# A change to a kernel

A Trainium2 kernel in raw Bass. Each change is traced through the code before it is run; then its result is given, and at the end why.

## The inputs

From the reference program:

~~~python
kernel_name = 'mk_adaln_attn_ffn_d2_seqx_r8_f1a274'
~~~

The reference program's inputs, by name, type and shape:

~~~text
x: float32 [4, 256, 256]
fside_BxSxS_0: float32 [4, 256, 256]
cond_512: float32 [4, 64]
L0_cond_w: float32 [256]
L0_cond_u: float32 [256]
L0_attn_Wq: float32 [256, 256]
L0_attn_Wk: float32 [256, 256]
L0_attn_Wv: float32 [256, 256]
L0_attn_Wo: float32 [256, 256]
L0_cond2_w: float32 [256]
L0_cond2_u: float32 [256]
L0_ffn_w1: float32 [1024, 256]
L0_ffn_g1: float32 [256]
L0_ffn_w2: float32 [1024, 256]
L0_ffn_g2: float32 [256]
L0_ffn_w3: float32 [256, 1024]
L0_ffn_g3: float32 [1024]
L1_cond_w: float32 [256]
L1_cond_u: float32 [256]
L1_attn_in_proj_w: float32 [1344, 256]
L1_attn_conv_w: float32 [768, 4]
L1_attn_conv_b: float32 [768]
L1_attn_dt_bias: float32 [64]
L1_attn_A_log: float32 [64]
L1_attn_D: float32 [64]
L1_attn_norm_w: float32 [512]
L1_attn_out_proj_w: float32 [256, 512]
L1_cond2_w: float32 [256]
L1_cond2_u: float32 [256]
L1_ffn_w_gate: float32 [8, 256]
L1_ffn_w1: float32 [8, 704, 256]
L1_ffn_w2: float32 [8, 256, 704]
L1_ffn_w3: float32 [8, 704, 256]
~~~

## The kernel

This version passes the check below. Parts that the changes do not touch are left out, as marked.

~~~python
import concourse.bass as bass
from concourse import mybir
from contextlib import ExitStack
from math import exp
P = 128
B, T, D = 4, 256, 256
N = B * T
CT = D // P
NT = N // P
HALF = 512
NCH = N // HALF
NH, HD = 16, 16
# ... lines 13 to 42 left out
def build(nc, a, arow, ypair, out):
# ... lines 44 to 50 left out
    with ExitStack() as ctx:
# ... lines 52 to 58 left out
        K = 1024
# ... lines 60 to 64 left out
        R = sb("R", [P, 4, NCH, CT * HALF])
# ... lines 66 to 110 left out
        sums = [arena[:, w:w + K] for w in range(8 * K, 12 * K, K)]
# ... lines 112 to 117 left out
        qT, kT = [by_half(13), R[:, 0].rearrange("p c (a n) -> p c a n", a=CT)], by_half(15)
# ... lines 119 to 123 left out
        pt_mid = [R[:, 3, c] for c in range(NCH)]
# ... lines 125 to 149 left out
        sg = R[:, 0:2].rearrange("p m c n -> p (m c n)").rearrange("p (i n) -> p i n", i=NT)
# ... lines 151 to 159 left out
        xw = [w.rearrange("p (c n) -> p c n", c=NC) for w in
              (arena[:, 16 * K + 512:18 * K + 512], R[:, 2].rearrange("p c n -> p (c n)"))]
# ... lines 162 to 168 left out
        ddt = arena[:, 25 * K:27 * K].rearrange("p (c i h) -> p c i h", c=NC, i=NT)
        ut = arena[:, 27 * K + 512:28 * K]
        vt = arena[:, 28 * K:28 * K + 512]
        t1 = arena[:, 28 * K + 512:28 * K + 768]
        rsb, btok, gm = pair(28 * K + 768, P), pair(29 * K, P), pair(29 * K + 256, Q)
        diag = ekvq[:, 0:XT * P].rearrange("p (k n) -> p k n", k=XT)
        anegb = sb("anegb", [P, SH])
        def placed(name, words, shape, dt):
            return nc.alloc_sbuf_tensor_at(name, shape, dt, offset=arena_at + 4 * words)
        ring = arena[:, 0:RING * EW].rearrange("p (r n) -> p r n", r=RING)
        o = RING * EW
        rows = inproj[:].rearrange("p a n -> p (a n)")[:, 512:512 + NT * D].rearrange("p (i n) -> p i n", i=NT)
        xtok = A[:].rearrange("p a n -> p (a n)").rearrange("p (i n) -> p i n", i=NT)
        xin = arena[:, o:o + XR * D].rearrange("p (r n) -> p r n", r=XR)
        o += XR * D
        xbT = [arena[:, o + 256 * i:o + 256 * (i + 1)].rearrange("p (k n) -> p k n", k=CT) for i in range(2)]
        o += 512
        sl = [arena[:, o + 768 * i:o + 768 * (i + 1)] for i in range(2)]
        o += 2 * 768
        yb = [arena[:, o + 256 * i:o + 256 * (i + 1)] for i in range(YB)]
        o += 256 * YB
        assert o <= 30 * K
        hb = [R[:, 0].rearrange("p c n -> p (c n)")[:, 768 * i:768 * (i + 1)] for i in range(2)]
        spent_gate = R[:, 1].rearrange("p c n -> p (c n)")
        posoh = spent_gate[:, 0:512].bitcast(BF).rearrange("p (s i n) -> p s i n", s=2, i=NT)
        tokv = spent_gate[:, 512:512 + NT * 2 * NU].bitcast(BF).rearrange("p (s i h v b) -> p s i h v b", s=2, i=NT, h=2, v=2)
        y01 = arena[:, 0:2 * NT * D].rearrange("p (s i n) -> p s i n", s=2, i=NT)
        yw = arena[:, 2 * NT * D:3 * NT * D].rearrange("p (i n) -> p i n", i=NT)
        uiota = sb("uiota", [P, NU])
        within_of = sb("within_of", [P, 2, FETCHES])
        again = sb("again", [P, 2 * NE])
        iop = sb("iop", [P, UNIT])
        pcol = sb("pcol", [P, 1])
        padrow = sb("padrow", [P, BLK])
        tcol = sb("tcol", [P, 2, NT])
        ub = sb("ub", [P, P], BF)
        oneb = sb("oneb", [P, P], BF)
        lg = sb("lg", [P, NT, NE])
        top = dmats[1][:, 512:512 + NT * NE].rearrange("p (i e) -> p i e", i=NT)
        tix = sb("tix", [P, NT, NE], U32)
        tixf = dmats[1][:, 576:576 + NT * NE].rearrange("p (i e) -> p i e", i=NT)
        oh = dmats[1][:, 384:384 + 2 * NT * NE].rearrange("p (s i e) -> p s i e", s=2, i=NT)
        mb = sb("mb", [P, NT, NE], BF)
        pick = dmats[1][:, 640:640 + 2 * NT * NE].rearrange("p (s i e) -> p s i e", s=2, i=NT)
        pick2 = dmats[1][:, 768:768 + 4 * NT * NE].rearrange("p (i l e) -> p i l e", i=2 * NT, l=2)
        rnk = sb("rnk", [P, 2, NT])
        pos = sb("pos", [P, 2, NT])
        quo = sb("quo", [P, 2, NT])
        unit = sb("unit", [P, 2 * NT])
        fromtab = sb("fromtab", [P, 2 * NT, 2])
        delta = sb("delta", [P, NT])
        wt = sb("wt", [P, 2, NT])
        here = dmats[0][:, 0:2 * NT * NU].rearrange("p (i u) -> p i u", i=2 * NT)
        nunit = sb("nunit", [P, NE])
        fullodd, cum, etab = (sb(n, [P, 2, NE]) for n in ("fullodd", "cum", "etab"))
        ble = dmats[1][:, 0:FETCHES * 2 * NE].rearrange("p (b l e) -> p b l e", b=FETCHES, l=2)
        tabf = sb("tabf", [P, FETCHES])
        tabu = sb("tabu", [P, FETCHES], U32)
        tab = sb("tab", [P, FETCHES], U32)
        idf = sb("idf", [P, BLK])
        spare = sb("spare", [P, BLK])
        oid = sb("oid", [P, BLK], U32)
        gid = sb("gid", [P, BLK], U32)
        PS = ctx.enter_context(nc.psum_tensor("PS", [P, 8, HALF], F))
        PSB = PS[:, :, :].rearrange("p b n -> p (b n)")
        def bank(i, n=HALF):
            return PS[:, i, 0:n]
        ld = {k: sem("ld_" + k) for k in ("x", "f", "const", "small", "ffn", "attn", "ssd", "gb", "route")}
        ld_ring = [sem(f"ld_ring{i}") for i in range(RING)]
        ld_xin = [sem(f"ld_xin{i}") for i in range(XR)]
        ld_dn = [sem(f"ld_dn{i}") for i in range(RING)]
        ld_y = [sem(f"ld_y{i}") for i in range(4)]
        st_row = sem("st_row")
        st_y = sem("st_y")
        st_out = sem("st_out")
        NAMES = """dve_self act_self pool_self pe_cond act_cond dve_fmin act_euk dve_fc dve_den act_guess dve_R dve_scan
            act_wabs act_ek pe_wsum dve_winv act_tanh dve_tern act_exw act_atanh dve_ln act_sg dve_A pe_q pe_k pe_v
            act_q dve_k dve_v pe_sc dve_max act_exp pe_pt act_pt pe_z dve_zn pe_wo dve_x pe_at act_atok dve_xq pe_h
            act_sw dve_h act_ss3 pool_z3 dve_scale3 act_y3 dve_hq pe_hqt pe_o act_o pe_ot pe_gate act_gate pe_xbc
            act_cv dve_cv act_xc pe_dt dve_dtx act_sp2 dve_dt pe_tok dve_tok pool_stp pe_seg act_seg pool_m pe_yd
# ... lines 249 to 255 stand in the diff
            def done(ins, name=own):
                count[name] = count.get(name, 0) + 1
                ins.then_inc(S[name], 1)
                eng.wait_ge(S[name], count[name])
            return done
        def rows_of(s, q):
            return ypair[N * s + 2 * P * q:N * s + 2 * P * (q + 1), :].rearrange("(i p) n -> p i n", p=P)
        block = ctx.enter_context(nc.Block())
        @block.sync
        def _(sp):
            def load(dst, src, group):
                sp.dma_start(dst, src).then_inc(ld[group], 16)
            load(fT, a["fT"], "f")
            load(wu[:], a["wu"], "small")
            load(condT[:], a["condT"], "small")
            load(ones[:], a["ones"], "small")
            load(notfirst[:], a["notfirst"], "small")
            load(xT[:], a["xT"], "x")
            for w, n in enumerate(("w1T", "w2T", "w3T")):
                load(R[:, 1 + w].rearrange("p c n -> p (c n)"), a[n], "ffn")
            for n, m in (("ident", ident), ("negmask", negmaskf), ("ugt", ugt), ("tri", tri),
                         ("step", step), ("iota", iota)):
                load(m[:], a[n], "const")
            load(wqkv, a["wqkv"], "attn")
            load(wo, a["wo"], "attn")
            load(hmask[:], a["hmask"], "attn")
            for n, m in (("inproj", inproj), ("outproj", outproj), ("convw", convw), ("convb", convb), ("dtb", dtb),
                         ("alog", alog), ("dskip", dskip), ("normw", normw), ("wgate", wgate), ("gtf", gtf), ("lef", lef),
                         ("cmask", cmask)):
                load(m[:], a[n], "ssd")
            for n, m in (("uiota", uiota), ("within_of", within_of), ("again", again), ("iop", iop), ("pcol", pcol),
# ... lines 287 to 292 stand in the diff
            for c in range(2):
                sp.wait_ge(S["act_atok"], c + 1)
                sp.dma_start(arow[512 * c:512 * (c + 1), :].rearrange("(i p) n -> p i n", p=P), rows[:, 4 * c:4 * c + 4, :])\
                    .then_inc(st_row, 16)
            sp.wait_ge(S["pe_op"], NT)
            sp.wait_ge(S["dve_tab"], 1)
            for n in range(FETCHES):
                r = n % RING
                if n >= RING:
                    sp.wait_ge(S["pe_y"], STEP_OF[n - RING] + 1)
                if n == 1:
                    sp.wait_ge(ld_xin[0], 16)
                e = sp.value_load(tab[0:1, n:n + 1], min_val=0, max_val=NE - 1)
                we = a["moe"][bass.ds(e, 1), :, :].rearrange("e p n -> (e p) n")
                sp.dma_start(ring[:, r, 0:CT * UPW], we[:, 0:CT * UPW]).then_inc(ld_ring[r], 16)
                sp.dma_start(ring[:, r, CT * UPW:EW], we[:, CT * UPW:EW]).then_inc(ld_dn[r], 16)
            sp.wait_ge(st_y, 16 * BLK)
            for q in range(4):
                sp.dma_start(y01[:, 0, 2 * q:2 * q + 2, :], rows_of(0, q)).then_inc(ld_y[q], 16)
            for i in range(0, NT, 2):
                sp.wait_ge(S["dve_out"], i // 2 + 1)
                sp.dma_start(out[P * i:P * (i + 2), :].rearrange("(i p) n -> p i n", p=P), xtok[:, i:i + 2, :])\
                    .then_inc(st_out, 16)
            sp.wait_ge(st_out, 16 * NT // 2)
        @block.gpsimd
        def _(pool):
            done = chained(pool, "pool_self")
            pool.memset(vv[:, :, :, HD:VW], 0.0).then_inc(S["pool_pad"], 1)
            done(pool.memset(half[:], 0.5))
            done(pool.memset(mhalf[:], -0.5))
            pool.wait_ge(ld["gb"], 32)
            pool.wait_ge(ld["const"], 6 * 16)
            for ct in range(CT):
                for l in range(2):
                    last = pool.tensor_scalar(diagg[:, ct, l, :], ident[:], gcol[:, ct, l:l + 1], None, ALU.mult)
            last.then_inc(S["pool_diag"], 1)
            def roots(c):
                t = slice(4 * c, 4 * c + 4)
                pool.wait_ge(S["dve_msq"], c + 1)
                pool.tensor_tensor(root[:, t], msq[:, t], half[:].broadcast_to([P, 4]), ALU.pow).then_inc(S["pool_root"], 1)
                done(pool.tensor_tensor(rms1[:, t], msq[:, t], mhalf[:].broadcast_to([P, 4]), ALU.pow))
            def out_scales(c):
                t, four = slice(4 * c, 4 * c + 4), [P, 4, 2]
                pool.wait_ge(S["dve_den"], 8 + c + 1)
                done(pool.tensor_tensor(oscale[:, t, :], den[:, t, :], rms1[:, t].unsqueeze(2).broadcast_to(four), ALU.mult))
                pool.tensor_tensor(oscale[:, t, :], oscale[:, t, :], wat[:, 0:2].unsqueeze(1).broadcast_to(four), ALU.mult)\
                    .then_inc(S["pool_osc"], 1)
            def weighted(i):
                pool.wait_ge(S["dve_h"], 2 * i + 2)
                if i >= 4:
                    pool.wait_ge(S["act_y3"], i - 3)
                pool.tensor_tensor(z3[i % 4], hh[i % 2], gb, ALU.mult).then_inc(S["pool_z3"], 1)
            def roots3(p):
                t = slice(2 * p, 2 * p + 2)
                pool.wait_ge(S["act_ss3"], 2 * p + 2)
                done(pool.tensor_scalar(msq3[:, t], ss3[:, t], 1.0 / H, 1e-8, ALU.mult, ALU.add))
                pool.tensor_tensor(root3[:, t], msq3[:, t], half[:].broadcast_to([P, 2]), ALU.pow).then_inc(S["pool_root"], 1)
                done(pool.tensor_tensor(rms3[:, t], msq3[:, t], mhalf[:].broadcast_to([P, 2]), ALU.pow))
                done(pool.tensor_scalar(rms3[:, t], rms3[:, t], wat[:, 2:3], None, ALU.mult))
            def out_scales3(p):
# ... lines 353 to 358 stand in the diff
            out_scales(1)
            for i in range(NT):
                weighted(i)
                if i >= 2 and i % 2 == 0:
                    roots3(i // 2 - 1)
                if i >= 3 and i % 2:
                    out_scales3(i // 2 - 1)
            roots3(NT // 2 - 1)
            out_scales3(NT // 2 - 1)
            def steps(i):
                if i >= 2:
                    pool.wait_ge(S["pe_seg"], 4 * (i - 1))
                pool.tensor_tensor(stp[i % 2], dA[:, i, :].unsqueeze(2).broadcast_to([P, SH, Q]),
                                   step[:].unsqueeze(1).broadcast_to([P, SH, Q]), ALU.mult).then_inc(S["pool_stp"], 1)
            def masked_decay(i, half):
                pool.wait_ge(S["act_seg"], 4 * i + 2 * half + 2)
                pool.wait_ge(S["dve_tok"], i + 1)
                part = lm[i % 2][:, 32 * half:32 * half + 32, :]
                pool.tensor_tensor(part, part, gm[i % 2].unsqueeze(1).broadcast_to([P, 32, Q]), ALU.mult).then_inc(S["pool_m"], 1)
            pool.wait_ge(ld["ssd"], 12 * 16)
            for k in range(XT):
                last = pool.tensor_scalar(diag[:, k, :], ident[:], dskip[:, k:k + 1], None, ALU.mult)
            last.then_inc(S["pool_diag"], 1)
            pool.wait_ge(S["dve_dt"], 1)
            steps(0)
            pool.wait_ge(S["pe_gate"], NT)
            steps(1)
            masked_decay(0, 0)
            masked_decay(0, 1)
            for i in range(NT - 1):
                if i + 2 < NT:
                    steps(i + 2)
                masked_decay(i + 1, 0)
                masked_decay(i + 1, 1)
            def gather(s):
                b = STEPS[s][1]
                if s >= XR:
                    pool.wait_ge(S["pe_xbt"], s - XR + 1)
                pool.indirect_dma_start(xin[:, s % XR, :], None, arow,
                                        bass.IndirectOffsetOnAxis(ap=gid[:, b:b + 1], axis=0)).then_inc(ld_xin[s % XR], 16)
            pool.wait_ge(st_row, 32)
            pool.wait_ge(S["dve_gid"], 1)
            for s in range(XR):
                gather(s)
            for s in range(BLK):
                b = STEPS[s][1]
                pool.wait_ge(S["act_y"], s + 1)
                pool.indirect_dma_start(ypair, bass.IndirectOffsetOnAxis(ap=oid[:, b:b + 1], axis=0),
                                        yb[s % YB], None).then_inc(st_y, 16)
                if s + XR < BLK:
                    gather(s + XR)
        @block.scalar
        def _(act):
            done = chained(act, "act_self")
            sc = nc.scalar
            LN_EXP = "natural_log_exp_and_others"
            sc.preload_act_table(ACT.Sigmoid)
            act.wait_ge(S["pe_cond"], 1)
            sc.activation(tf[:], bank(7, B), ACT.Sigmoid).then_inc(S["act_cond"], 1)
            sc.preload_act_table_set(LN_EXP)
            act.wait_ge(ld["small"], 64)
            done(sc.activation(ew[:], wu[:, :, 0, :], ACT.Exp))
            sc.activation(ew[:], ew[:], ACT.Exp, scale=-1.0).then_inc(S["act_exw"], 1)
            def decay(i):
                m, c = divmod(i, 2)
                act.wait_ge(S["dve_dec"], 1)
                if i >= 2:
                    act.wait_ge(S["dve_scan"], 2 * (i - 1))
                for n in range(4):
                    ct, b = divmod(n, 2)
                    sc.activation(dmats[i % 2][:, n * T:(n + 1) * T], notfirst[:], ACT.Copy,
                                  scale=dec[:, m, ct, 2 * c + b:2 * c + b + 1]).then_inc(S["act_decay"], 1)
            def scaled_inputs(i, w):
                m, c = divmod(i, 2)
                src, dst, name = ((ek, ekq, "act_ekq"), (ekv, ekvq, "act_ekvq"))[w]
                act.wait_ge(S["dve_dec"], 2)
                act.wait_ge(S["act_ek"], c + 1)
                if w:
                    act.wait_ge(S["dve_fc"], min(c, i) + 1)
                if i:
                    act.wait_ge(S["dve_scan"], 2 * i - 1 + w)
                for n in range(4):
                    ct, b = divmod(n, 2)
# ... lines 442 to 451 left out
            def bonus(i):
                m, c = divmod(i, 2)
                if i:
                    act.wait_ge(S["dve_num"], i)
                for ct in range(CT):
                    cols = slice(ct * HALF, (ct + 1) * HALF)
                    sc.activation(sums[0][:, cols], fT[:, c, cols], ACT.Exp, bias=wu[:, m, 1, ct:ct + 1])\
                        .then_inc(S["act_euk"], 1)
            def reciprocal_guess(i):
                db, df = sums[3], sums[2]
                act.wait_ge(S["dve_den"], i + 1)
                done(sc.activation(db, df, ACT.Relu, bias=tiny[:, 0:1]))
                done(sc.activation(db, db, ACT.Ln, bias=tiny[:, 1:2]))
                sc.activation(db, db, ACT.Exp, scale=-1.0).then_inc(S["act_guess"], 1)
# ... lines 466 to 469 left out
            for w in range(3):
                done(sc.activation(A[:].rearrange("p a n -> p (a n)"), R[:, 1 + w].rearrange("p c n -> p (c n)"), ACT.Abs,
# ... lines 472 to 481 left out
            for w in range(3):
                wv = R[:, 1 + w].rearrange("p c n -> p (c n)")
# ... lines 484 to 546 left out
            for c in range(2):
                act.wait_ge(S["dve_A"], 3 + c)
                sc.activation(sqf[c], A[:, :, c * HALF:(c + 1) * HALF], ACT.Square).then_inc(S["act_sq"], 1)
            def silu(i):
                act.wait_ge(S["pool_osc"], i // 4 + 1)
# ... lines 552 to 565 left out
            def out_rows(i):
                act.wait_ge(S["pe_o"], i + 1)
                act.wait_ge(S["pool_osc"], i // 2 + 3)
# ... lines 569 to 701 left out
            act.wait_ge(S["dve_mask"], 2)
            sc.activation(wt[:, 0, :], delta[:], ACT.Sigmoid)
            sc.activation(wt[:, 1, :], delta[:], ACT.Sigmoid, scale=-1.0).then_inc(S["act_xtok"], 1)
            act.wait_ge(S["dve_tokv"], 1)
            sc.activation(tokv[:].rearrange("p s i h v b -> p (s i h) v b")[:, :, 1, :], here[:].rearrange("p i (h b) -> p (i h) b", h=2),
                          ACT.Copy, scale=pcol[:]).then_inc(S["act_xtok"], 1)
            sc.preload_act_table(ACT.Silu)
            def turned_block(b):
                act.wait_ge(S["pe_xbt"], b + 1)
                if b >= 2:
                    act.wait_ge(S["pe_up"], 3 * (b - 1))
                sc.activation(xbT[b % 2].rearrange("p k n -> p (k n)"), bank(6, 256), ACT.Copy).then_inc(S["act_xbt"], 1)
            def silu_block(s):
                kind, u, w = STEPS[s][0], 3 * (s % 2), sl[s % 2]
                if s >= 2:
                    if STEPS[s - 2][0] == "whole":
                        act.wait_ge(S["dve_hb"], s - 1)
                    else:
                        act.wait_ge(S["pe_ht"], TURNED[s - 2])
                m = UNIT if kind == "one" else P
                act.wait_ge(S["pe_up"], 3 * s + 1)
                sc.activation(w[0:m, 0:512], PS[0:m, u, :], ACT.Silu).then_inc(S["act_si"], 1)
                act.wait_ge(S["pe_up"], 3 * s + 2)
                if kind == "two":
                    sc.activation(w[:, 512:640], PS[:, u + 1, 0:128], ACT.Silu)
                    sc.activation(w[:, 640:704], PS[:, u + 1, 256:320], ACT.Silu).then_inc(S["act_si"], 1)
                else:
                    n = 192 if kind == "one" else 256
                    sc.activation(w[0:m, 512:512 + n], PS[0:m, u + 1, 0:n], ACT.Silu).then_inc(S["act_si"], 1)
            def result(b):
                act.wait_ge(S["pe_y"], b + 1)
                if b >= YB:
                    act.wait_ge(st_y, 16 * (b - YB + 1))
                sc.activation(yb[b % YB], bank(7, 256), ACT.Copy).then_inc(S["act_y"], 1)
            turned_block(0)
            for b in range(BLK):
                silu_block(b)
                if b + 1 < BLK:
                    turned_block(b + 1)
                if b:
                    result(b - 1)
            result(BLK - 1)
            act.wait_ge(st_y, 16 * BLK)
            for q in range(4):
                act.dma_start(y01[:, 1, 2 * q:2 * q + 2, :], rows_of(1, q)).then_inc(ld_y[q], 16)
            for i in range(NT):
                if i % 2 == 0:
                    act.wait_ge(ld_y[i // 2], 32)
                sc.activation(yw[:, i, :], y01[:, 1, i, :], ACT.Copy, scale=wt[:, 1, i:i + 1]).then_inc(S["act_yw"], 1)
        @block.vector
        def _(dve):
            done = chained(dve, "dve_self")
            v = nc.vector
            dve.wait_ge(ld["f"], 16)
            for ct in range(CT):
                done(v.tensor_scalar(ek[:, ct, :], fT[:, ct, :], 30.0, None, ALU.min), "dve_fmin")
            dve.wait_ge(S["act_exw"], 1)
            dve.wait_ge(S["act_cond"], 1)
            done(v.tensor_scalar(hf[:], tf[:], 0.5, 0.5, ALU.mult, ALU.add))
            done(v.tensor_scalar(cb[:], tf[:], 0.2, 0.8, ALU.mult, ALU.add))
            done(v.tensor_tensor(dec[:], ew[:].unsqueeze(3).broadcast_to([P, 4, CT, B]),
                                 hf[:].unsqueeze(1).unsqueeze(1).broadcast_to([P, 4, CT, B]), ALU.mult), "dve_dec")
            done(v.tensor_scalar(omd[:], dec[:], -1.0, 1.0, ALU.mult, ALU.add))
            done(v.scalar_tensor_tensor(dq[:], dec[:], 1.0, omd[:], ALU.add, ALU.mult))
            done(v.tensor_scalar(dq[:], dq[:], 1e-12, None, ALU.max), "dve_dec")
            done(v.reciprocal(rdq[:], dq[:]))
            done(v.memset(tiny[:, 0:1], -1e-8))
            done(v.memset(tiny[:, 1:2], 1e-8))
            dve.wait_ge(ld["small"], 64)
            def tiles(w):
                return w.rearrange("p (a b t) -> p a b t", a=CT, b=B // NCH)
            def inputs(c):
                bs = slice(c * B // NCH, (c + 1) * B // NCH)
                done(v.tensor_tensor(tiles(fc[:, c, :]), tiles(fT[:, c, :]),
                                     cb[:, bs].unsqueeze(1).unsqueeze(3).broadcast_to([P, CT, B // NCH, T]), ALU.mult))
                dve.wait_ge(S["act_ek"], c + 1)
                done(v.tensor_tensor(ekv[:, c, :], ek[:, c, :], fc[:, c, :], ALU.mult), "dve_fc")
            def gate_step(i, k):
                m, c = divmod(i, 2)
                g, nf, df, db = sums
# ... lines 782 to 787 stand in the diff
                    ends = y.rearrange("p (a b t) -> p a b t", a=CT, b=2)[:, :, :, T - 1]
                    done(v.tensor_tensor(ends, ends, rdq[:, m, :, 2 * c:2 * c + 2], ALU.mult))
                    done(v.tensor_tensor_scan(y[:, 0:N - 1][:, ::-1], dmat[:, 1:N][:, ::-1], y[:, 0:N - 1][:, ::-1], y[:, N - 1:N],
                                              ALU.mult, ALU.add), "dve_scan")
                if k == 0:
                    dve.wait_ge(S["act_euk"], CT * (i + 1))
                    done(v.scalar_tensor_tensor(df, g, E30, df, ALU.min, ALU.add), "dve_den")
                if k == 3:
                    done(v.scalar_tensor_tensor(g, g, E30, fc[:, c, :], ALU.min, ALU.mult))
                    done(v.tensor_tensor(nf, nf, g, ALU.add), "dve_num")
# ... lines 798 to 810 stand in the diff
                done(v.tensor_scalar(winv[:], wsc[:], 1e-8, None, ALU.add))
                done(v.reciprocal(winv[:], winv[:]), "dve_winv")
                done(v.tensor_scalar(wtmp[:], wsc[:], -1.0, 1.0, ALU.mult, ALU.add))
                done(v.reciprocal(wtmp[:], wtmp[:]))
                done(v.tensor_scalar(wsc[:], wsc[:], 1.0, None, ALU.add))
                done(v.tensor_tensor(wtmp[:], wtmp[:], wsc[:], ALU.mult), "dve_ln")
            def keys(c, mt, b):
                dve.wait_ge(S["pe_k"], CT * c + mt + 1)
                done(v.tensor_copy(kT[:, c, mt, :], bank(b)), "dve_k")
            def values(i, src, made):
                dve.wait_ge(S["pe_v"], made)
                done(v.tensor_copy(vv[:, i, :, 0:HD], src.rearrange("p (h d) -> p h d", h=NH)), "dve_v")
            inputs(0)
            gate_step(0, 1)
            gate_step(0, 0)
            gate_step(0, 2)
            gate_step(0, 3)
            gate_step(0, 5)
            gate_step(0, 6)
            gate(0, 0)
            ternary_scales()
            inputs(1)
            gate_step(1, 1)
            def ternary(w):
                dve.wait_ge(S["act_tanh"], w + 1)
                done(v.tensor_scalar(wter[:, w, :], R[:, 1 + w].rearrange("p c n -> p (c n)"), MAGIC, MAGIC,
                                     ALU.add, ALU.subtract), "dve_tern")
            dve.wait_ge(ld["const"], 6 * 16)
            done(v.tensor_copy(identb[:], ident[:]))
            done(v.tensor_copy(negmask[:], negmaskf))
            done(v.tensor_scalar(ub[:], negmask[:], 0.0, None, ALU.is_lt))
            done(v.tensor_copy(oneb[:], ones[:]))
            for mt in range(CT):
                keys(0, mt, 2 + mt)
            for i in range(4):
                values(i, bank(4 + i, D), i + 1)
            def add_attention(i):
                dve.wait_ge(S["pe_wo"], i + 1)
                sl = xT[:, :, i * P:(i + 1) * P]
                done(v.tensor_tensor(sl, sl, PS[:, 7, 0:256].rearrange("p (a n) -> p a n", a=CT), ALU.add), "dve_x")
            def inverse_sums(p):
                dve.wait_ge(S["act_exp"], 8 * (p + 1))
                done(v.reciprocal(rinv[:, p % 2, :], esum[:, p % 2, :]), "dve_rinv")
            def normalise(p):
                dve.wait_ge(S["act_rT"], p + 1)
                o = 256 * (p % 2)
                done(v.tensor_tensor(zT[p // 2 % 2][:, o:o + 256], PS[:, 6 + p % 2, 0:256], rT[:, p % 2, :], ALU.mult), "dve_zn")
            def maxima(u):
                tt = (u // 4) % 2
                dve.wait_ge(S["pe_sc"], u + 1)
                if u >= 2:
                    dve.wait_ge(S["act_exp"], 4 * (u - 1))
                src = PSB[:, 2 * (u % 2) * HALF:(2 * (u % 2) + 2) * HALF].rearrange("p (j s) -> p j s", j=4)
                done(v.tensor_reduce(nmx[:, u % 2, :], src[:, :, 0:P * (tt + 1)], X, ALU.max, negate=True), "dve_max")
            def gate_part(n):
                i, k = 1 + n // FRAME, n % FRAME
                for part in ((0,), (2,), (3,), (5, 6), ())[k]:
                    gate_step(i, part)
                if n == 3:
                    gate(0, 1)
                if k == 4 and i < 7:
                    gate_step(i + 1, 1)
            for u in range(32):
                if u % 2 and u >= 3:
                    inverse_sums(u // 2 - 1)
                maxima(u)
                if u % 4 == 0 and u >= 8:
                    add_attention(u // 4 - 2)
                if u in (1, 2, 3):
                    ternary(u - 1)
                for n in PARTS[u]:
                    gate_part(n)
                if u in (11, 12):
                    keys(1, u - 11, 5)
                if u in (17, 18):
                    for i in (2 * u - 30, 2 * u - 29):
                        values(i, PS[:, 5, 256 * (i % 2):256 * (i % 2) + 256], 2 * u - 28)
                if u % 2 == 0 and u >= 4:
                    normalise(u // 2 - 2)
            inverse_sums(15)
# ... lines 891 to 904 left out
            def peaks(p):
                dve.wait_ge(S["pe_at"], p + 1)
                b = PEAK_BANK[p]
                done(v.tensor_reduce(peak[:, 2 * p:2 * p + 2, :], PS[:, b:b + 2, :].rearrange("p i (l n) -> p i l n", l=2), X,
                                     ALU.max, apply_absolute_value=True), "dve_peak")
            def mean_squares(c):
                dve.wait_ge(S["pe_ss"], c + 1)
                done(v.tensor_scalar(msq[:, 4 * c:4 * c + 4], PS[:, 4 + 3 * c, 0:4], 1.0 / D, 1e-8, ALU.mult, ALU.add), "dve_msq")
            def denominators(c):
                t = slice(4 * c, 4 * c + 4)
                dve.wait_ge(S["pool_root"], c + 1)
                done(v.scalar_tensor_tensor(den[:, t, :], root[:, t].unsqueeze(2).broadcast_to([P, 4, 2]), 1e-4, peak[:, t, :],
                                            ALU.mult, ALU.max), "dve_den")
                done(v.reciprocal(iden[:, t, :], den[:, t, :]), "dve_iden")
            def quantised(c):
                cols = slice(c * HALF, (c + 1) * HALF)
                dve.wait_ge(S["pe_rows"], c + 1)
                for l in range(2):
# ... lines 923 to 925 left out
                    done(v.tensor_scalar(xqT[l][:, :, cols], yq[l], MAGIC, MAGIC, ALU.add, ALU.subtract), "dve_xq")
# ... lines 927 to 951 left out
            def scales3(p):
                t = slice(2 * p, 2 * p + 2)
                dve.wait_ge(S["pool_root"], p + 3)
# ... lines 955 to 957 left out
            def whole(i):
# ... lines 959 to 961 left out
                done(v.tensor_scalar(hq[i % 2], y3[i % 2], MAGIC, None, ALU.subtract), "dve_hq")
            def turned_hidden(i):
# ... lines 964 to 966 left out
                done(v.tensor_copy(hqT[i % 2], PS[:, 5 + i % 2, :].bitcast(BF).rearrange("p (k n) -> p k n", k=HT)), "dve_hqt")
            dve.wait_ge(S["pool_osc"], 2)
# ... lines 969 to 994 left out
            for n in range(6):
# ... lines 996 to 999 left out
                for back in (1, 2, 3):
                    done(v.scalar_tensor_tensor(o[:, :, back:], s[:, :, 0:T - back], convw[:, k, 3 - back:4 - back],
                                                o[:, :, back:], ALU.mult, ALU.add), "dve_cv" if back == 3 else "dve_self")
# ... lines 1003 to 1010 left out
            def front(i):
# ... lines 1012 to 1020 left out
                for c in range(1, 5 - i % 2):
                    m = Q * c
                    done(v.tensor_tensor(heads(xw[i % 2][0:m, c - 1, :]), heads(PS[0:m, 2, :]), per_head(ddt[0:m, c - 1, i, :], m),
                                         ALU.mult), "dve_xw" if c == 4 - i % 2 else "dve_self")
# ... lines 1025 to 1073 left out
            def top_two(c):
# ... lines 1075 to 1081 left out
                done(v.tensor_tensor(delta[:, h], top[:, h, 0], top[:, h, 1], ALU.subtract))
                done(v.tensor_tensor(mb[:, h, :], oh[:, 0, h, :], oh[:, 1, h, :], ALU.add), "dve_mask")
            def places(c):
# ... lines 1085 to 1091 left out
                done(v.tensor_scalar(quo[:, :, h], quo[:, :, h], MAGIC, MAGIC, ALU.add, ALU.subtract))
# ... lines 1093 to 1097 left out
            def blocks():
# ... lines 1099 to 1102 left out
                done(v.tensor_scalar(nunit[:], nunit[:], MAGIC, MAGIC, ALU.add, ALU.subtract))
                done(v.tensor_scalar(full, full, MAGIC, MAGIC, ALU.add, ALU.subtract))
# ... lines 1105 to 1114 left out
                done(v.scalar_tensor_tensor(etab[:, 0, :], cum[:, 0, :], 2.0, nunit[:], ALU.mult, ALU.subtract))
                done(v.tensor_tensor(etab[:, 1, :], cum[:, 1, :], etab[:, 0, :], ALU.add))
                done(v.scalar_tensor_tensor(etab[:, 1, :], etab[:, 1, :], LASTU + 1.0, odd, ALU.subtract, ALU.mult))
            def tokens_of_blocks():
# ... lines 1119 to 1126 left out
                done(v.tensor_tensor(unit[:], unit[:], fromtab[:, :, 1], ALU.subtract))
# ... lines 1128 to 1171 left out
            def turned_hidden(s):
                kind, u, h = STEPS[s][0], 3 * (s % 2), hb[s % 2]
                dve.wait_ge(S["pe_ht"], TURNED[s])
                dve.wait_ge(S["pe_y"], s - 1)
                if kind == "two":
                    done(v.tensor_copy(h[:, 0:512], bank(u)))
                    done(v.tensor_copy(h[:, 512:640], PS[:, u + 1, 0:128]))
                    done(v.tensor_copy(h[0:64, 640:768], PS[0:64, u + 1, 128:256]), "dve_ht")
                else:
                    done(v.tensor_copy(h[:, 0:640].rearrange("p (f n) -> p f n", f=5)[:, :, 0:UNIT],
                                       bank(u, 5 * UNIT).rearrange("p (f n) -> p f n", f=5)))
                    done(v.tensor_copy(h[0:64, 640:640 + UNIT], PS[0:64, u, 5 * UNIT:6 * UNIT]), "dve_ht")
# ... lines 1184 to 1198 left out
        def _(pe):
# ... lines 1200 to 1217 left out
            pe.wait_ge(S["dve_A"], 1)
# ... lines 1219 to 1225 left out
            def second_half(u):
                if u == 9:
                    pe.wait_ge(S["dve_A"], 2)
# ... lines 1229 to 1246 left out
            def scores(u):
                i, g = divmod(u, 4)
                b, tt = divmod(i, 2)
# ... lines 1250 to 1279 left out
            def values(u):
                i, g = divmod(u, 4)
                b, tt = divmod(i, 2)
# ... lines 1283 to 1325 left out
            def turn_in(p):
                pe.wait_ge(S["pool_diag"], 1)
                pe.wait_ge(S["dve_A"], 3 + p // 2)
                if p == 3:
                    pe.wait_ge(S["dve_peak"], 1)
# ... lines 1331 to 1335 left out
            def square_sums(c):
# ... lines 1337 to 1339 left out
                last.then_inc(S["pe_ss"], 1)
            def scale_rows(c):
                pe.wait_ge(S["dve_iden"], c + 1)
                pe.wait_ge(S["dve_peak"], c + 2)
# ... lines 1344 to 1347 left out
                last.then_inc(S["pe_rows"], 1)
# ... lines 1349 to 1358 left out
            def turn_hidden(i):
                pe.wait_ge(S["dve_hq"], i + 1)
                if i >= 2:
                    pe.wait_ge(S["dve_hqt"], i - 1)
# ... lines 1363 to 1366 left out
            def down(i):
                pe.wait_ge(S["dve_hqt"], i + 1)
# ... lines 1369 to 1379 left out
            def steps_in(ch):
                pe.wait_ge(ld["ssd"], 12 * 16)
                pe.wait_ge(S["dve_A"], 5 + ch)
# ... lines 1383 to 1411 left out
            pe.wait_ge(S["dve_A"], 6)
# ... lines 1413 to 1497 left out
            def within(i):
                if i:
                    pe.wait_ge(S["dve_hg"], i)
                else:
                    pe.wait_ge(S["pool_diag"], 2)
# ... lines 1503 to 1566 left out
            def logits(c):
                pe.wait_ge(S["dve_A"], 7 + c)
# ... lines 1569 to 1647 left out
            def up_block(s, part):
                kind = STEPS[s][0]
                if part == 0:
# ... lines 1651 to 1654 left out
                    if s >= 2:
                        if STEPS[s - 2][0] == "whole":
                            pe.wait_ge(S["dve_hb"], s - 1)
                        else:
                            pe.wait_ge(S["dve_ht"], TURNED[s - 2])
# ... lines 1660 to 1665 left out
            def turn_hidden(s):
# ... lines 1667 to 1673 left out
                last.then_inc(S["pe_ht"], 1)
            def down_block(s):
# ... lines 1676 to 1678 left out
                else:
                    pe.wait_ge(S["dve_ht"], TURNED[s])
# ... lines 1681 to 1804 left out
~~~

## The check

Each version is built for the chip and then run in the instruction-level simulator with its race detector on. The run must end, and the outputs must be finite and agree with the reference within bounds. A version can fail by a data race, a semaphore race, a deadlock, NaN or inf, wrong values, a read of memory that it has not written, or a refusal by the build. The simulator fills memory that was never written with NaN and refuses most reads of bytes that still belong to an earlier tile.

## Change 1, to the kernel above

~~~diff
--- before.py
+++ after.py
@@ -249,7 +249,7 @@
             pe_yo dve_hg act_opw pe_op pe_lg dve_mask pe_rank dve_tab pe_xtok act_xtok pe_xbt act_xbt act_si dve_hb
             pe_y act_y dve_tokv pe_ids dve_gid dve_out pe_up pe_w act_w dve_xdt dve_xw pe_s act_s act_xbd pe_t
             act_hgt act_rs dve_dec act_decay pool_pad dve_rinv pe_r act_rT dve_num act_ekq act_ekvq act_sq act_yw
-            dve_hqt dve_iden dve_msq dve_peak pe_rows pe_ss pool_diag pool_osc pool_root dve_ht pe_ht""".split()
+            dve_hqt dve_iden dve_msq dve_peak pe_rows pe_ss pool_diag pool_osc pool_root dve_ht pe_ht pool_R""".split()
         S = {n: sem(n) for n in NAMES}
         def chained(eng, own):
             count = {}
@@ -287,6 +287,7 @@
                          ("padrow", padrow), ("tcol", tcol)):
                 load(m[:], a[n], "route")
             sp.wait_ge(S["dve_R"], 8)
+            sp.wait_ge(S["pool_R"], 6)
             sp.wait_ge(S["act_euk"], 16)
             load(gb, a["gb"], "gb")
             load(gcol[:], a["gcol"], "gb")
@@ -353,6 +354,10 @@
                 t = slice(2 * p, 2 * p + 2)
                 pool.wait_ge(S["dve_scale3"], p + 1)
                 pool.tensor_tensor(oscale3[:, t], den3[:, t], rms3[:, t], ALU.mult).then_inc(S["pool_osc"], 1)
+            for i in range(2, 8):
+                m, c = divmod(i, 2)
+                pool.wait_ge(S["dve_R"], i + 1)
+                pool.tensor_tensor(R[:, m, c, :], sums[1], sums[2], ALU.mult).then_inc(S["pool_R"], 1)
             roots(0)
             roots(1)
             out_scales(0)
@@ -782,6 +787,8 @@
                 x, y, name = (ekq, df, "act_ekq") if k == 1 else (ekvq[:], nf, "act_ekvq")
                 dmat = dmats[i % 2]
                 if k in (1, 2):
+                    if i >= 3:
+                        dve.wait_ge(S["pool_R"], i - 2)
                     dve.wait_ge(S["act_decay"], 4 * (i + 1))
                     dve.wait_ge(S[name], 4 * (i + 1))
                     done(v.tensor_tensor_scan(y, dmat[:, 0:N], x, 0.0, ALU.mult, ALU.add))
@@ -798,13 +805,18 @@
                 if k == 5:
                     dve.wait_ge(S["act_guess"], i + 1)
                     done(v.scalar_tensor_tensor(df, df, 1e-8, db, ALU.max, ALU.mult))
-                    done(v.scalar_tensor_tensor(df, df, 2.0, db, ALU.subtract, ALU.mult))
-                if k == 6:
+                    done(v.scalar_tensor_tensor(df, df, 2.0, db, ALU.subtract, ALU.mult), "dve_R" if i >= 2 else "dve_self")
+                if k == 6 and i < 2:
                     done(v.scalar_tensor_tensor(R[:, m, c, :], nf, -1.0, df, ALU.mult, ALU.mult), "dve_R")
             def gate(m, c):
                 dve.wait_ge(S["act_sg"], 2 * m + c + 1)
                 a_ = A[:, :, c * HALF:(c + 1) * HALF]
-                done(v.tensor_tensor(a_, a_, R[:, m, c, :].rearrange("p (a n) -> p a n", a=CT), ALU.mult), "dve_A")
+                r_ = R[:, m, c, :].rearrange("p (a n) -> p a n", a=CT)
+                if m:
+                    dve.wait_ge(S["pool_R"], 2 * m + c - 1)
+                    done(v.scalar_tensor_tensor(a_, a_, -1.0, r_, ALU.mult, ALU.mult), "dve_A")
+                else:
+                    done(v.tensor_tensor(a_, a_, r_, ALU.mult), "dve_A")
             def ternary_scales():
                 dve.wait_ge(S["pe_wsum"], 1)
                 done(v.tensor_scalar(wsc[:], bank(6, 3), 1.0 / (D * H), None, ALU.mult))
~~~

### Trace

1. The hunks, in order.
 - NAMES gains `pool_R`, one more semaphore made by `sem(n)`.
 - The sync queue gains `sp.wait_ge(S["pool_R"], 6)` between the `dve_R` wait and the `act_euk` wait, ahead of `load(gb, ...)` and `load(gcol[:], ...)`.
 - The gpsimd queue gains a loop for i = 2..7: wait `dve_R` >= i+1, write `R[:, m, c, :]` from `sums[1]` and `sums[2]`, increment `pool_R`. It sits just before `roots(0)`.
 - `gate_step`, k in (1, 2): for i >= 3 a wait on `pool_R` >= i-2.
 - k == 5: the second instruction increments `dve_R` for i >= 2, `dve_self` otherwise. k == 6 is kept only for i < 2.
 - `gate(m, c)`: for m >= 1, a wait on `pool_R` >= 2m+c-1 and a `scalar_tensor_tensor` with factor -1.0; for m = 0 the old multiply.

2. Counts of `dve_R`. Steps i = 0 and 1 increment it through k == 6 and give 1 and 2. Steps i = 2..7 increment it through k == 5 and give 3..8. The Pool wait `i + 1` is then 3 for i = 2, 6 for i = 5 and 8 for i = 7. The sync queue's `dve_R` >= 8 is still reachable in number. `done` counts per name on the Vector queue, so its own follow-up wait agrees with these counts.

3. Counts of `pool_R`. Product i makes the count i-1: i = 2 gives 1, i = 5 gives 4, i = 7 gives 6. Step 3 on Vector waits for 1, which is product 2; step 7 waits for 5, which is product 6. `gate(1, 0)` waits for 2+0-1 = 1 (product 2); `gate(2, 1)` for 4 (product 5); `gate(3, 1)` for 6 (product 7). All indices match.

4. Sign. The old R was `nf * -1.0 * df`. For i >= 2 the Pool writes `nf * df`, and `gate` with m >= 1 computes `(a_ * -1.0) * r_`. The product with A is the same. For m = 0, R still carries the minus and the plain multiply is kept. No difference in value arises here.

5. Operands. `sums` are slices of `arena` in SBUF and R is an SBUF tensor made by `sb`; no PSUM operand reaches the Pool, which the Trainium skill says cannot access PSUM. `sums[1]` is [P, 1024], and R[:, m, c, :] is CT*HALF = 1024 wide. The shapes agree, and `tensor_tensor` is an instruction the Pool already runs here.

6. Is `df` or `nf` rewritten under the Pool's read? Within step i, `nf` is last written at k == 3 and `df` at the second k == 5 instruction, which carries the increment. The next writers are the scans of step i+1, k == 1 for `df` and k == 2 for `nf`, and both now wait for `pool_R` >= (i+1)-2, the product of step i. That closes the reuse between steps. After i = 7 later tenants of words 9K to 11K stand in lines left out, so that part stays open.

7. Does the Pool's write into R come too early against the ternary reads of R[:, 1 + w]? The product waits for the k == 5 increment of the same step. In the old code k == 6 followed k == 5 directly on the Vector queue, so every wait that Vector had passed before its old write also precedes the Pool's write.

8. Now the Pool queue's own order. Its lines run:
 - `pool.memset(vv[:, :, :, HD:VW], 0.0)`, then the two memsets `half` and `mhalf`;
 - `pool.wait_ge(ld["gb"], 32)`;
 - `pool.wait_ge(ld["const"], 6 * 16)`, the `diagg` loop and its `pool_diag` increment;
 - definitions, which issue nothing;
 - the new loop, then `roots(0)`.
 So the first product, i = 2, is issued only after `ld["gb"]` reaches 32.

9. Who raises `ld["gb"]`? Each `load(..., "gb")` adds 16 through `.then_inc(ld[group], 16)`. The two printed loads are `load(gb, a["gb"], "gb")` and `load(gcol[:], a["gcol"], "gb")`, together 32. Both stand on the sync queue after `sp.wait_ge(S["dve_R"], 8)` and the new `sp.wait_ge(S["pool_R"], 6)`. A wait holds its queue, so neither DMA starts until both values are met.

10. Can `pool_R` reach 6 first? Its only increments printed are those of the new loop, which lies behind the `ld["gb"]` wait in step 8. The circle is: Pool waits for gb at 32, sync waits for `pool_R` at 6, and `pool_R` stays at 0 because Pool is stopped.

11. Would the circle exist without the added sync wait? Vector runs steps 0, 1 and 2: no `pool_R` wait for i < 3, and `dve_R` reaches 3. At `gate_step(3, 1)` the line `dve.wait_ge(S["pool_R"], i - 2)` asks for 1 and finds 0. `dve_R` therefore stops at 3, and sync stays at its earlier `dve_R` >= 8. So there are two circles, one through Vector and one direct.

12. Could some unseen line feed gb or `pool_R`? `pool_R` is a name new in this diff, and all its uses stand in the diff. For `ld["gb"]`, an unseen extra load would be on some other queue, but the sync queue between the route loads and the gb loads is printed in full. In the old kernel the early Pool wait did no harm, since `dve_R` reached 8 with no help from Pool beyond the `pool_pad` memset.

13. Weighing. Counts, signs, shapes and the reuse of `sums` between steps hold up; later tenants of that region are undecided. The stop in steps 8 to 11 does not depend on timing: Vector halts at step 3, sync at `dve_R` >= 8, Pool at `ld["gb"]` >= 32, and the other queues run dry behind them. Any possible later race would lie beyond that point. The run is forecast to end in a deadlock.

Verdict before the run: it deadlocks (chance of passing: 2 in 100).

### Result

The version deadlocked.

~~~text
DeadlockException: Deadlock detected!
simulate(): machine quiescent with 40 timeline(s) still parked — deadlock:
  Core 0: PL waits for SP, SP waits for DVE, DVE waits for PL.
  Core 0: PL is stuck at I-577 (EventSemaphore, just before kernel.py:328): ld_gb (Sem107) is 0 and must be >= 32. SP I-92 (DMACopy, kernel.py:267) would add 16, but comes 1 instruction after I-91, where SP is stuck; 1 more instruction would add to it.
  Core 0: SP is st
~~~

## Trying a fix

Steps 8 to 11 found it: PL's I-577 wants `ld_gb` at 32 and has 0; I-92, behind SP's stuck I-91, would add 16. The cut message omits SP's semaphore. The products need no gb data, so their loop belongs ahead of Pool's gb wait, keeping sync's guard.

~~~diff
--- before.py
+++ after.py
@@ -322,4 +322,8 @@
             done(pool.memset(half[:], 0.5))
             done(pool.memset(mhalf[:], -0.5))
+            for i in range(2, 8):
+                m, c = divmod(i, 2)
+                pool.wait_ge(S["dve_R"], i + 1)
+                pool.tensor_tensor(R[:, m, c, :], sums[1], sums[2], ALU.mult).then_inc(S["pool_R"], 1)
             pool.wait_ge(ld["gb"], 32)
             pool.wait_ge(ld["const"], 6 * 16)
@@ -355,8 +359,4 @@
                 pool.wait_ge(S["dve_scale3"], p + 1)
                 pool.tensor_tensor(oscale3[:, t], den3[:, t], rms3[:, t], ALU.mult).then_inc(S["pool_osc"], 1)
-            for i in range(2, 8):
-                m, c = divmod(i, 2)
-                pool.wait_ge(S["dve_R"], i + 1)
-                pool.tensor_tensor(R[:, m, c, :], sums[1], sums[2], ALU.mult).then_inc(S["pool_R"], 1)
             roots(0)
             roots(1)
~~~

Product 2 then needs only `dve_R` at 3, which Vector reaches alone. Each product releases the next step, `pool_R` reaches 6, and sync issues both gb loads before Pool needs them. The counts are unchanged. The main risk is a left-out writer of `sums[1]`, `sums[2]` or R that waits only for `dve_R`, which now precedes the Pool product; the deadlock would have hidden that race. A pass is more likely than not. Chance of passing: 72 in 100.

The patched version passed the check.

The pass confirms that the products can run ahead of the gb wait, and no left-out writer of `sums[1]`, `sums[2]` or R raised a fault in the simulator; the patched version was not run on a chip. The patch cures the fault and keeps the whole change. It gives up no overlap, since gb now waits for `pool_R` >= 6 in any case. One phrase of the try is too strong: Vector reaches `dve_R` at 3 without any Pool product, but not alone, since it also waits for Scalar's increments such as `act_guess`.

## Why change 1 failed

The deciding rule comes from the code: a wait holds everything behind it on its queue. The kernel before the change had the same early Pool wait. It was harmless because k == 6 ran on Vector for every i, so the count that sync needs did not depend on Pool work behind that wait. A chip would hang too (not run), since the Trainium skill lists unsatisfiable semaphore waits as a cause of hangs.

The trace in hindsight. The forecast of a deadlock was right, and steps 8 to 11 decided it. The message's ring is the one that step 11 drew through Vector.

The counts of step 3 recompute: `pool_R` runs 1 to 6, and `gate(3, 1)` asks for 6.

Step 6 left later tenants of words 9K to 11K to omitted lines. The patched version has the same products and the same waits on them, and raised no fault, which settles that doubt for the simulator. Step 7 argued from Vector's order alone; the pass agrees with it.

To carry over. When work moves to another engine's queue, list the waits already ahead of it there and trace whether their increments now depend on the moved work's own signal.
